# A change to a kernel

A Trainium2 kernel in raw Bass. Each change is traced through the code before it is run; then its result is given, and at the end why.

## The inputs

The reference program's inputs, by name, type and shape:

~~~text
x: float32 [12500, 64]
src: int32 [212500]
dst: int32 [212500]
edge_attr_16: float32 [212500, 16]
L0_gnn_enc_W: float32 [64, 64]
L0_gnn_enc_b: float32 [64]
L0_gnn_msg_W1: float32 [3, 144, 64]
L0_gnn_msg_b1: float32 [3, 64]
L0_gnn_msg_W2: float32 [3, 64, 64]
L0_gnn_msg_b2: float32 [3, 64]
L0_gnn_gru_Wih: float32 [3, 64, 192]
L0_gnn_gru_Whh: float32 [3, 64, 192]
L0_gnn_gru_bih: float32 [3, 192]
L0_gnn_gru_bhh: float32 [3, 192]
L0_gnn_ro_W1: float32 [64, 64]
L0_gnn_ro_b1: float32 [64]
L0_gnn_ro_W2: float32 [64, 64]
L0_gnn_ro_b2: float32 [64]
~~~

## The kernel

This version passes the check below. Parts that the changes do not touch are left out, as marked.

~~~python
import concourse.bass as bass
from concourse import mybir
from contextlib import ExitStack
F32 = mybir.dt.float32
BF16 = mybir.dt.bfloat16
I32 = mybir.dt.int32
U32 = mybir.dt.uint32
ALU = mybir.AluOpType
ACT = mybir.ActivationFunctionType
AX = mybir.AxisListType
LAYERS = 3
HID = 64
EDGE_DIM = 16
NODES = 12500
EDGES = 212500
EDGE_TILES = 8
STEP = EDGE_TILES * 128
STEPS = -(-EDGES // STEP)
WINDOW = 96
KEDGE = WINDOW + 1 + EDGE_DIM
GROUP = 4
GROUPS = STEPS // GROUP
BLOCKS = 2
RUN = EDGE_TILES // BLOCKS
PAIR = 2 * HID
HOT = WINDOW + 2
LOADS = 16 * (1 + GROUP)
REACH = 48
AHEAD = 22
ROWS = BLOCKS * REACH
LOOP_STEPS = 8
LOOPS = STEPS // LOOP_STEPS
CHUNK = 468
CPART = CHUNK // 4
CHUNKS = -(-NODES // CHUNK)
LOOPED = CHUNKS - 1
HALF = LOOP_STEPS // 2
NPAD = CHUNKS * CHUNK
NWIN = NPAD + WINDOW
MAX_PASSES = NODES // WINDOW + 1
LAST_NODES = NODES - (CHUNKS - 1) * CHUNK
LAST_PARTS = -(-LAST_NODES // 8) * 2
NLAST = (CHUNKS - 1) * CHUNK + LAST_PARTS * 4
END_PARTS = 96
END = NLAST - 2 * END_PARTS
SPANS = [(c * CHUNK, CHUNK // 4, 4) for c in range(CHUNKS - 1)] + [((CHUNKS - 1) * CHUNK, (END - (CHUNKS - 1) * CHUNK) // 4, 4), (END, END_PARTS, 2)]
FAST_CHUNKS = len(SPANS)
END_STAGES = [[(FAST_CHUNKS - 1, j) for j in range(LOOP_STEPS)],
              [(FAST_CHUNKS - 1, 0), (FAST_CHUNKS - 2, 5), (FAST_CHUNKS - 1, 1), (FAST_CHUNKS - 1, 2), (FAST_CHUNKS - 2, 6),
               (FAST_CHUNKS - 1, 3), (FAST_CHUNKS - 1, 4), (FAST_CHUNKS - 2, 7), (FAST_CHUNKS - 1, 5), (FAST_CHUNKS - 1, 6), (FAST_CHUNKS - 1, 7)]]
GATHER_SLOTS = LOOP_STEPS
LAST_EDGES = EDGES - (STEPS - 1) * STEP
LAST_TILES = -(-LAST_EDGES // 128)
LAST_ROWS = LAST_EDGES - (LAST_TILES - 1) * 128
assert STEPS == GROUP * GROUPS and LAST_TILES == RUN + 1
SHORT = 16 * (EDGE_TILES - LAST_TILES)
CREDIT = GATHER_SLOTS
ROW_SLOTS = 4
PAIRS = CHUNKS // 2
X_PIECES = [(0, 1), (1, 4), (4, 9), (9, 14)]
ENC_PAIRS = PAIRS + 1
RANGES_AFTER = 10
WEIGHTS = 16
ONES = 6
assert CHUNKS == 2 * PAIRS + 1 and LOOPED == LOOPS
GRU_OPS = 6
NORM_OPS = 9
EPS = 1e-5
def build(nc, io):
    with ExitStack() as ctx:
        def sb(name, shape, dt=F32):
            return ctx.enter_context(nc.sbuf_tensor(name, shape, dt))
        def sem(name):
            return ctx.enter_context(nc.semaphore(name))
        p_tab = [nc.dram_tensor(f"p_tab{l}", [NPAD, HID], F32).ap() for l in range(LAYERS)]
        q_tab = [nc.dram_tensor(f"q_tab{l}", [NWIN, HID], F32).ap() for l in range(LAYERS)]
        rel_tab = nc.dram_tensor("rel_tab", [BLOCKS, STEPS * 128], F32).ap()
# ... lines 78 to 130 left out
        apart = sb("apart", [128, 1])
        state = sb("state", [128, NWIN])
        sums = sb("sums", [128, NWIN + 4])
        x_halves = sums[:, 0:ENC_PAIRS * CHUNK]
        idx_all = sb("idx_all", [128, STEPS, EDGE_TILES], U32)
        idx = [sb(f"idx{h}", [128, HALF, EDGE_TILES], U32) for h in range(2)]
# ... lines 137 to 159 left out
        folds = sb("folds", [128, BLOCKS, PAIR])
        counts_all = sb("counts", [128, 2 * CHUNK], BF16)
        counts = [counts_all[:, s * GROUP * BLOCKS * 34:(s + 1) * GROUP * BLOCKS * 34].rearrange("p (b c) -> p b c", c=34) for s in range(2)]
        chunk = counts_all[:].bitcast(F32)[:, 0:CHUNK]
        chunk_sum = sb("chunk_sum", [128, CHUNK])
        zr = sb("zr", [128, CHUNK])
        n_hi = sb("n_hi", [128, CHUNK])
        zdiff = sb("zdiff", [128, CHUNK])
        h_next = sb("h_next", [128, CHUNK])
        spots = zdiff[0:STEPS // 2, 0:2 * STEPS].rearrange("p (k s) -> p k s", k=2)
        units = h_next[:, 0:128]
        rn, npre, diff = n_hi[0:HID, :], zdiff[0:HID, :], h_next[0:HID, :]
        stage = sb("stage", [CPART, 2, 4, HID])
        enc_stage = [p_src_all[0:CPART, 4 + 2 * s:6 + 2 * s].rearrange("p a g f -> p (a g f)").rearrange(
            "p (h t j f) -> p h t j f", h=2, t=2, j=4) for s in range(2)]
        hid = sb("hid", [HID + 1, CHUNK])
        x_rows = sb("x_rows", [CPART, 4, HID])
        y = sb("y", [CPART, 4, HID])
# ... lines 178 to 186 left out
        bank = [ctx.enter_context(nc.psum_tensor(f"bank{i}", [128, 512], F32)) for i in range(5)]
# ... lines 188 to 190 left out
        work_ps = ctx.enter_context(nc.psum_tensor("work_ps", [128, 3 * EDGE_TILES * HID], F32))
# ... lines 192 to 199 left out
        spots_ps = sum_ps[:, 256:256 + HOT]
        row_ps = sum_ps[:, 256 + HOT:257 + HOT]
        count_ps = sum_ps[0:34, 128:128 + WINDOW]
        consts = sem("consts")
        dst_in = sem("dst_in")
        steps_in = sem("steps_in")
        weights_in = sem("weights_in")
        extremes = sem("extremes")
        reduced = sem("reduced")
        ranges_ps = sem("ranges_ps")
        setup = sem("setup")
        vw_ps = sem("vw_ps")
        vw_sb = sem("vw_sb")
        zero_rows = sem("zero_rows")
        zeroed = sem("zeroed")
        cleared = sem("cleared")
        sums_clear = sem("sums_clear")
        state_in = sem("state_in")
        bias_ready = sem("bias_ready")
        enc_bias_ps = sem("enc_bias_ps")
        enc_bias = sem("enc_bias")
        idx_all_in = sem("idx_all_in")
        first_in = sem("first_in")
        first_done = sem("first_done")
        rel_stored = sem("rel_stored")
        apart_done = sem("apart_done")
        prepared = sem("prepared")
        edges_in = [sem(f"edges_in{s}") for s in range(2)]
        rows_in = [sem(f"rows_in{s}") for s in range(2)]
        ahead_in = [sem(f"ahead_in{s}") for s in range(2)]
        windows_clear = sem("windows_clear")
        shifted = sem("shifted")
        ranged = sem("ranged")
        bias_rows = sem("bias_rows")
        hot_t_made = sem("hot_t_made")
        mixed = sem("mixed")
        with_edge = sem("with_edge")
# ... lines 237 to 268 left out
        enc_ps = sem("enc_ps")
        enc_h = sem("enc_h")
        gates_ps = sem("gates_ps")
        zr_ready = sem("zr_ready")
# ... lines 273 to 284 left out
        def done(k):
            return k + (CREDIT + 1)
        def slot_free(k, slots=2):
            return k + (CREDIT + 1 - slots)
        def single_free(k):
            return k + CREDIT
        def arrivals(k, s, each, slots=2):
            return (k - s) * (each // slots) + each
        def cols(c):
            return bass.ds(c * CHUNK, CHUNK)
        def before(l, c):
            return c + l * CHUNKS
        def stored_before(l, c):
            return 32 * (c + CHUNKS * l + ENC_PAIRS // 2)
        def all_stored(eng, l, chunks=CHUNKS):
            eng.wait_ge(stored[0], 32 * (chunks * l + ENC_PAIRS // 2))
            if l == 0:
                eng.wait_ge(stored[1], 32 * (ENC_PAIRS // 2))
        def enc_rows(table, i):
            rows = table.rearrange("(c p j) f -> p c (j f)", p=CPART, j=4)
            return rows[:, i::ENC_PAIRS]
        def settle(eng):
            eng.sem_inc(pace, 1)
        def load_flags(eng):
            eng.wait_ge(windows, 1)
            return (eng.value_load(flags[0:1, 0:1], min_val=1, max_val=MAX_PASSES),
                    eng.value_load(flags[0:1, 1:2], min_val=0, max_val=STEPS + MAX_PASSES))
        def run_slow(eng, l, passes, lead=None, front=None, back=None, trail=None, chunk_begin=None,
                     chunk_stage=None, end_pass=None, end_passes=None):
            k0 = 0 if l == 0 else passes * (l * STEPS)
            last = k0 + passes * STEPS - 1
            def part(what, i, k, g, j):
                if what:
                    n = i * LOOP_STEPS + j
                    what(l, n, k + n, (g[0] + n, g[1]), j % GATHER_SLOTS)
            def round_of_steps(i, k, g, first=False, final=False):
                for j in range(LOOP_STEPS):
                    if j + 2 < LOOP_STEPS or not final:
                        part(lead, i, k, g, j + 2)
                    if j + 1 < LOOP_STEPS or not final:
                        part(front, i, k, g, j + 1)
                    if j or not first:
                        part(trail, i, k, g, j - 1)
                    part(back, i, k, g, j)
            with eng.Fori(0, passes) as w:
                k = k0 + w * STEPS
                part(lead, 0, k, (0, 0), 0)
                part(lead, 0, k, (0, 0), 1)
                part(front, 0, k, (0, 0), 0)
                round_of_steps(0, k, (0, 0), first=True)
                with eng.Fori(1, LOOPS - 1) as i:
                    round_of_steps(i, k, (0, 0))
                round_of_steps(LOOPS - 1, k, (0, 0), final=True)
                part(trail, LOOPS - 1, k, (0, 0), LOOP_STEPS - 1)
                if end_pass:
                    end_pass(l, w, k + (STEPS - 1))
            if end_passes:
                end_passes(l)
            if chunk_stage:
                with eng.Fori(0, LOOPED) as c:
                    chunk_begin(l, c)
                    for j in range(LOOP_STEPS):
                        chunk_stage(l, j, c, last)
                chunk_begin(l, LOOPED)
                for j in range(LOOP_STEPS):
                    chunk_stage(l, j, LOOPED, last)
        def chunk_stages(m):
            i, j = m // LOOP_STEPS, m % LOOP_STEPS
            if i == 0:
                return []
            if i < LOOPS - 1:
                return [(i - 1, j)]
            if j < HALF:
                return [(i - 1, 2 * j), (i - 1, 2 * j + 1)]
            return ([(i, 0), (i, 1), (i, 2)], [(i, 3), (i, 4), (i, 5)], [(i, 6), (i, 7), (i + 1, 0), (i + 1, 1), (i + 1, 2)],
                    [(i + 1, 3), (i + 1, 4)])[j - HALF]
        def last_of(l, c):
            return l * STEPS + (8 * c + 7 if c < LOOPS - 1 else STEPS - HALF - 1 if c == LOOPS - 1 else
                                STEPS - HALF if c == LOOPS else STEPS - 1)
        def nth(l, c):
            return c + l * FAST_CHUNKS
        def wide(c):
            return SPANS[c][1] * SPANS[c][2]
        def span_rows(table, c):
            at, p, each = SPANS[c]
            return table[at:at + p * each].rearrange("(p j) f -> p j f", j=each)
        def nodes_of(c):
            return slice(SPANS[c][0], SPANS[c][0] + wide(c))
        def results_of(c):
            return (bank[0] if c == LOOPS else n_ps)[0:SPANS[c][1], 0:SPANS[c][2] * HID]
        def group_bases(eng, kind, g):
            return nc.values_load_multi_w_load_instructions(
                base_i[0:1, GROUP * g:GROUP * (g + 1)], engines=(kind,), min_val=0, max_val=NODES,
                skip_runtime_bounds_check_because="base_i is a destination, at most NODES")[1]
        def parts(c):
            return LAST_PARTS if isinstance(c, int) and c == CHUNKS - 1 else CPART
        def chunk_rows(table, c, n=CPART):
            rows = table.rearrange("(c p j) f -> c p j f", p=CPART, j=4)
            return rows[bass.ds(c, 1), 0:n].rearrange("o p j f -> (o p) j f")
        enc_ps_of = [(sum_ps, zr_ps), (n_ps, pq_ps)]
        def pq_view(ps, n=CPART):
            return ps[0:n, :].rearrange("p (j t f) -> p j t f", j=4, t=2)
        block = ctx.enter_context(nc.Block())
        @block.sync
        def _(sp):
            sp.dma_start(enc_wt[HID:128], io["enc_wt"]).then_inc(enc_in, 16)
            sp.dma_start(w1_nodes[HID:128], io["w1_nodes"]).then_inc(enc_in, 16)
            for q in range(len(X_PIECES)):
                piece = slice(X_PIECES[q][0] * CHUNK, X_PIECES[q][1] * CHUNK)
                sp.dma_start(x_halves[:, piece], io["x_halves"][:, piece]).then_inc(x_in[q], 16)
            sp.dma_start(dst_steps, io["dst_steps"]).then_inc(steps_in, 16)
# ... lines 396 to 398 left out
            for i in range(ENC_PAIRS):
                halves = 2 if i + ENC_PAIRS < CHUNKS else 1
                sp.wait_ge(enc_staged, i + 1)
                settle(sp)
                for t, table in enumerate((p_tab[0], q_tab[0][0:NPAD, :])):
                    sp.dma_start(enc_rows(table, i), enc_stage[i % 2][:, 0:halves, t].rearrange("p h j f -> p h (j f)")).then_inc(stored[i % 2], 16)
            sp.wait_ge(first_done, 1)
# ... lines 406 to 408 left out
            sp.wait_ge(zeroed, 1)
            sp.dma_start(q_tab[0][NPAD:NWIN, :], zeros[0:WINDOW, 0:HID]).then_inc(zero_rows, 16)
            for l in range(1, LAYERS):
                sp.dma_start(q_tab[l][NLAST:NWIN, :].rearrange("(p j) f -> p j f", j=2),
                             zeros[0:(NWIN - NLAST) // 2, 0:2 * HID].rearrange("p (j f) -> p j f", j=2)).then_inc(zero_rows, 16)
            passes, slow = load_flags(sp)
            def lead(l, m, k, g, s):
                if s % HALF == 0:
                    h = s // HALF
                    sp.wait_ge(added, done(k) - (HALF + 1))
                    settle(sp)
                    sp.dma_start(idx[h][:], io["src"][:, bass.ds(m, HALF), :]).then_inc(idx_in[h], 16)
            def front(l, m, k, g, s):
                s = s % 2
                if isinstance(m, int) and m == 0:
                    all_stored(sp, l)
                sp.wait_ge(combined, slot_free(k))
                settle(sp)
                sp.dma_start(pick[s][WINDOW + 1:KEDGE, :].rearrange("f (t p) -> f t p", p=128),
                             io["edge_s"][bass.ds(m, 1)].rearrange("o (t f) p -> f (o t) p", f=EDGE_DIM)).then_inc(edge_in[s], 16)
                base = sp.value_load(base_i[0:1, bass.ds(m, 1)], min_val=0, max_val=NODES)
                sp.dma_start(source[0:WINDOW, l, s, :], q_tab[l][bass.ds(base, WINDOW), :]).then_inc(edge_in[s], 16)
            def end_pass(l, w, k):
                sp.sem_inc(pass_read, 1)
                sp.wait_ge(windows, (passes + 1) * l + w + 2)
                settle(sp)
            def end_passes(l):
                sp.wait_ge(windows, (passes + 1) * (l + 1) + 1)
                settle(sp)
            def chunk_begin(l, c):
                pass
            def chunk_stage(l, j, c, last):
                if l == LAYERS - 1 and j == 2:
                    sp.wait_ge(norm, c * NORM_OPS + 1)
                    settle(sp)
                    sp.dma_start(x_rows[0:parts(c)], chunk_rows(io["x_pad"], c, parts(c))).then_inc(xr_in, 16)
            sp.wait_ge(cleared, ONES)
            sp.wait_ge(zero_rows, 16 * LAYERS)
            sp.wait_ge(rel_stored, 16 * BLOCKS)
            def group_inputs(n, g):
                if n >= 2:
                    sp.wait_ge(mixed, GROUP * (n - 1))
                sp.dma_start(attrs[n % 2], io["edge_k"][g].rearrange("q (s p) -> q s p", p=128)).then_inc(edges_in[n % 2], 16)
                wide = GROUP * 128
                for b in range(BLOCKS):
                    sp.dma_start(hot_rows[n % 2][REACH * b:REACH * (b + 1), :],
                                 rel_tab[b:b + 1, wide * g:wide * (g + 1)].to_broadcast([REACH, wide])).then_inc(rows_in[n % 2], 16)
            def group_windows(l, n, g):
                bases = group_bases(sp, mybir.EngineType.SP, g)
                for j in range(GROUP):
                    here = q_tab[l][bass.ds(bases[j], REACH), :]
                    pairs = bass.AP(here.tensor, here.offset, [[HID, REACH], [1, PAIR]])
                    sp.dma_start(windows_of[GROUP * (n % 2) + j][0:REACH, 0:PAIR], pairs).then_inc(edges_in[n % 2], 16)
            def shift_counts(c):
                sp.wait_ge(kept, last_of(0, c) + 1)
                first = max(SPANS[c][0], 1)
                end = nodes_of(c).stop
                sp.dma_start(state[34:35, first:end], state[33:34, first - 1:end - 1]).then_inc(shifted, 16)
            def fast_rows(c):
                if c:
                    sp.wait_ge(norm, (c - 1) * NORM_OPS + 1)
                sp.dma_start(x_rows[0:SPANS[c][1], 0:SPANS[c][2]], span_rows(io["x_pad"], c)).then_inc(xr_in, 16)
            with sp.If(slow == 0):
                sp.wait_ge(windows_clear, 1)
                for l in range(LAYERS):
                    n0 = GROUPS * l
                    for g in range(2):
                        group_inputs(n0 + g, g)
                    if l == 1:
                        shift_counts(FAST_CHUNKS - 1)
                    all_stored(sp, l, FAST_CHUNKS)
                    for g in range(2):
                        group_windows(l, n0 + g, g)
                    for g in range(2, GROUPS):
                        group_inputs(n0 + g, g)
                        group_windows(l, n0 + g, g)
                        if l == LAYERS - 1 and g % 2:
                            fast_rows(g // 2 - 1)
                        if l == 0 and g % 2:
                            shift_counts(g // 2 - 1)
                    if l == 0:
                        shift_counts(LOOPED - 1)
                        shift_counts(LOOPED)
                for c in range(GROUPS // 2 - 1, FAST_CHUNKS):
                    fast_rows(c)
            with sp.Else():
                for l in range(LAYERS):
                    run_slow(sp, l, passes, lead, front, None, None, chunk_begin, chunk_stage, end_pass, end_passes)
        @block.gpsimd
        def _(pool):
            nc.gpsimd.memset(ident[:], 1.0).then_inc(consts, 1)
            nc.gpsimd.iota(iota_i[:], pattern=[[1, HOT]], base=-1, channel_multiplier=0)
            nc.gpsimd.iota(row_i[:], pattern=[[0, 1]], base=0, channel_multiplier=1)
            final = (LOOPS - 1) * LOOP_STEPS
            nc.gpsimd.iota(stair_i[:, 0:final], pattern=[[CHUNK, LOOPS - 1], [0, LOOP_STEPS]], base=0, channel_multiplier=0)
            for first, end, node in ((final, final + HALF, (LOOPS - 1) * CHUNK), (final + HALF, final + HALF + 1, LOOPS * CHUNK),
                                     (final + HALF + 1, STEPS, END)):
                nc.gpsimd.iota(stair_i[:, first:end], pattern=[[0, end - first]], base=node, channel_multiplier=0)
            nc.gpsimd.iota(rungs_i[:], pattern=[[WINDOW, MAX_PASSES]], base=0, channel_multiplier=0)
# ... lines 508 to 529 left out
            for n, rows in enumerate(ones):
                if n:
                    pool.wait_ge(cleared, n)
                nc.gpsimd.memset(rows, 1.0).then_inc(cleared, 1)
            nc.gpsimd.memset(state[0:HID, :], 0.0).then_inc(cleared, 1)
            passes, slow = load_flags(pool)
            def lead(l, m, k, g, s):
                h = s // HALF
                if s % HALF == 0:
                    pool.wait_ge(idx_in[h], arrivals(k, s, 16, LOOP_STEPS))
                pool.wait_ge(added, slot_free(k, GATHER_SLOTS))
                settle(pool)
                short = isinstance(m, int) and m == STEPS - 1
                for t in range(LAST_TILES if short else EDGE_TILES):
                    rows = LAST_ROWS if short and t == LAST_TILES - 1 else 128
                    pool.indirect_dma_start(
                        out=p_src[s][0:rows, t, :], out_offset=None, in_=p_tab[l][0:NODES, :],
                        in_offset=bass.IndirectOffsetOnAxis(ap=idx[h][0:rows, s % HALF, t:t + 1], axis=0)).then_inc(gathered[s], 16)
            def end_pass(l, w, k):
                pool.wait_ge(added, done(k))
                settle(pool)
                each = 16 * EDGE_TILES * STEPS // GATHER_SLOTS
                pool.inc_swdge_sem(gathered, [each] * (GATHER_SLOTS - 1) + [each - SHORT], mode="sub")
                pool.sem_inc(pass_read, 1)
# ... lines 554 to 571 left out
        def _(pe):
# ... lines 573 to 611 left out
            def lead(l, m, k, g, s):
                s = s % 2
                pe.wait_ge(hot_t_ready, done(k))
                pe.wait_ge(pick_ready, single_free(k))
                for g in range(EDGE_TILES):
                    last = nc.tensor.transpose(hott_ps[0:WINDOW, g * 128:(g + 1) * 128], hot_t[s][:, g, :], ident[:])
                last.then_inc(flipped, 1)
            def front(l, m, k, g, s):
                s = s % 2
                pe.wait_ge(pick_ready, done(k))
                pe.wait_ge(edge_in[s], arrivals(k, s, 32))
                pe.wait_ge(added, slot_free(k))
                for g in range(EDGE_TILES):
                    last = nc.tensor.matmul(pre_ps[s][:, g, :], pick[s][0:KEDGE, g * 128:(g + 1) * 128],
                                            source[0:KEDGE, l, s, :], start=True, stop=True)
                last.then_inc(combined, 1)
            def back(l, m, k, g, s):
                s = s % 2
                pe.wait_ge(hot_ready, done(k))
                pe.wait_ge(msg_ready, done(k))
                pe.wait_ge(summed, single_free(k))
                for g in range(EDGE_TILES):
                    last = nc.tensor.matmul(sum_ps[0:HID + 1, 0:WINDOW], msg[s][:, g, :], hot[s][:, g, :],
                                            start=(g == 0), stop=(g == EDGE_TILES - 1))
                last.then_inc(scattered, 1)
            def chunk_begin(l, c):
                n, w = before(l, c), 4 * parts(c)
                pe.wait_ge(chunk_h_in, n + 1)
                if l == LAYERS - 1:
                    pe.wait_ge(hid_ready, c + 1)
                if l == 0:
                    settle(pe)
                    nc.tensor.matmul(n_ps[HID:128, 0:w], enc_w[HID:128, :], chunk[HID:128, 0:w],
                                     start=True, stop=True).then_inc(enc_ps, 1)
                    pe.wait_ge(enc_h, c + 1)
                for ps, g in ((zr_ps, 0), (n_ps, 2 * HID)):
                    nc.tensor.matmul(ps[:, 0:w], gate_w[HID:128, l, g:g + 128], chunk[HID:128, 0:w], start=True, stop=False)
            def chunk_stage(l, j, c, last):
                n, w = before(l, c), 4 * parts(c)
                if j == 0:
                    pe.wait_ge(chunk_in, n + 1)
# ... lines 653 to 655 left out
                if j == 3:
                    pe.wait_ge(gru, GRU_OPS * (n + 1) + 1)
                    if l < LAYERS - 1:
                        pe.wait_ge(staged, n + 1)
                        hn = h_next[:, 0:w].rearrange("q (p j) -> q j p", j=4)
                        for q in range(4):
                            end = nc.tensor.matmul(pq_ps[0:parts(c), q * 128:(q + 1) * 128], hn[HID:128, q, :],
                                                   w1_nodes[HID:128, l + 1, :], start=True, stop=True)
                        end.then_inc(projected, 1)
# ... lines 665 to 668 left out
                if j == 4 and l == LAYERS - 1:
# ... lines 670 to 672 left out
                    for q in range(4):
                        end = nc.tensor.matmul(pq_ps[0:parts(c), q * HID:(q + 1) * HID], hv[:, q, :], ro_w2b[:],
                                               start=True, stop=True)
                    end.then_inc(y_ps, 1)
            def mix(k):
                l, m, n, s = k // STEPS, k % STEPS, k // GROUP, k % GROUP
                if s == 0:
                    pe.wait_ge(edges_in[n % 2], LOADS * (n // 2 + 1))
                    pe.wait_ge(ahead_in[n % 2], 16 * GROUP * (n // 2 + 1))
                    pe.wait_ge(hot_t_made, n + 1)
                if m == 0:
                    pe.wait_ge(bias_rows, 48 * (l + 1))
                nc.tensor.matmul(edge_ps[k % 2], attrs[n % 2][:, s, :], w1_edges[:, l, :], start=True, stop=True)
                nc.tensor.matmul(node_ps[k % 2], hot_rows[n % 2][0:ROWS + 1, s * 128:(s + 1) * 128],
                                 windows_of[k % (2 * GROUP)][0:ROWS + 1, :], start=True, stop=True).then_inc(mixed, 1)
            def spread_step(k):
                l, n, s = k // STEPS, k // GROUP, k % GROUP
                pe.wait_ge(folded, k + 1)
                if l == 0:
                    for b in range(BLOCKS):
                        nc.tensor.matmul(count_ps, counts[n % 2][:, s * BLOCKS + b, :], hot_ones[n % 2][:, s * BLOCKS + b, 1:WINDOW + 1],
                                         start=(b == 0), stop=(b == BLOCKS - 1))
                for b in range(BLOCKS):
                    last = nc.tensor.matmul(fold_ps, folds[:, b, :], hot_all[n % 2][:, s * BLOCKS + b, 1:WINDOW + 1],
                                            start=(b == 0), stop=(b == BLOCKS - 1))
                last.then_inc(spread_out, 1)
            def early_gates(l, c):
                pe.wait_ge(staged, min(nth(l, c), (LAYERS - 1) * FAST_CHUNKS))
                if l == LAYERS - 1:
                    pe.wait_ge(hid_ready, c)
                for ps, g in ((zr_ps, 0), (n_ps, 2 * HID)):
                    nc.tensor.matmul(ps[:, 0:wide(c)], gate_w[:, l, g:g + 128], state[:, nodes_of(c)], start=True, stop=False)
            def late_gates(l, c):
                w = wide(c)
                if l == 0:
                    pe.wait_ge(staged, nth(l, c))
                    pe.wait_ge(enc_h, LOOPS + 1)
                pe.wait_ge(chunk_in, nth(l, c) + 1)
                for ps, g in ((zr_ps, 0), (n_ps, 2 * HID)):
                    end = nc.tensor.matmul(ps[:, 0:w], sum_w[:, l, g:g + 128], chunk_sum[:, 0:w], start=(l == 0), stop=(l > 0))
                if l == 0:
                    pe.wait_ge(shifted, 16 * (c + 1))
                    for ps, g in ((zr_ps, 0), (n_ps, 2 * HID)):
                        end = nc.tensor.matmul(ps[:, 0:w], gate_w[:, l, g:g + 128], state[:, nodes_of(c)], start=False, stop=True)
                end.then_inc(gates_ps, 1)
            def fast_chunk(l, c, j):
                n, w, here, (_, p, each) = nth(l, c), wide(c), nodes_of(c), SPANS[c]
                if j == 0:
                    if n:
                        pe.wait_ge(staged, min(n, (LAYERS - 1) * FAST_CHUNKS))
                    if l == LAYERS - 1 and c:
                        pe.wait_ge(norm, (c - 1) * NORM_OPS + 4)
                    if l == 0:
                        first, end = here.start, NLAST if c == LOOPS else here.stop
                        nc.tensor.matmul(n_ps[HID:128, 0:end - first], enc_w[HID:128, :], state[HID:128, first:end],
                                         start=True, stop=True).then_inc(enc_ps, 1)
                        pe.wait_ge(enc_h, c + 1)
                        pe.wait_ge(shifted, 16 * (c + 1))
                    pe.wait_ge(chunk_in, n + 1)
                    for ps, g in ((zr_ps, 0), (n_ps, 2 * HID)):
                        nc.tensor.matmul(ps[:, 0:w], gate_w[:, l, g:g + 128], state[:, here], start=True, stop=False)
                        end = nc.tensor.matmul(ps[:, 0:w], sum_w[:, l, g:g + 128], chunk_sum[:, 0:w], start=False, stop=True)
                    end.then_inc(gates_ps, 1)
                if j == 3:
                    pe.wait_ge(gru, GRU_OPS * (n + 1))
                    if l < LAYERS - 1:
                        hn = state[:, here].rearrange("q (p j) -> q j p", j=each)
                        for q in range(each):
                            end = nc.tensor.matmul(zr_ps[0:p, q * PAIR:(q + 1) * PAIR], hn[HID:128, q, :],
                                                   w1_nodes[HID:128, l + 1, :], start=True, stop=True)
                        end.then_inc(projected, 1)
                    else:
                        nc.tensor.matmul(zr_ps[0:HID, 0:w], ro_w1[HID:128, :], state[HID:128, here],
                                         start=True, stop=True).then_inc(hid_ps, 1)
                if j == 4 and l == LAYERS - 1:
                    pe.wait_ge(hid_ready, c + 1)
                    hv = hid[:, 0:w].rearrange("q (p j) -> q j p", j=each)
                    for q in range(each):
                        end = nc.tensor.matmul(results_of(c)[:, q * HID:(q + 1) * HID], hv[:, q, :], ro_w2b[:],
                                               start=True, stop=True)
                    end.then_inc(y_ps, 1)
            with pe.If(slow == 0):
                pe.wait_ge(state_in, 16)
                for l in range(LAYERS):
                    k0 = l * STEPS
                    mix(k0)
                    for m in range(STEPS):
                        if m:
                            spread_step(k0 + m - 1)
                        if m + 1 < STEPS:
                            mix(k0 + m + 1)
                        for c, j in chunk_stages(m):
                            fast_chunk(l, c, j)
                    if l:
                        early_gates(l, FAST_CHUNKS - 1)
                    spread_step(k0 + STEPS - 1)
                    late_gates(l, FAST_CHUNKS - 1)
                    for j in (3, 4):
                        fast_chunk(l, FAST_CHUNKS - 1, j)
            with pe.Else():
                pe.sem_inc(flipped, CREDIT)
# ... lines 774 to 780 left out
                        pe.wait_ge(staged, CHUNKS * l + 1)
                    run_slow(pe, l, passes, lead, front, back, None, chunk_begin, chunk_stage)
        @block.scalar
        def _(act):
            act.wait_ge(w1_ps, 1)
            act.wait_ge(zeroed, 2)
            for h in range(2):
                half = slice(h * HID, (h + 1) * HID)
                last = nc.scalar.copy(enc_w1[half, h, :], pq_ps[half, 0:2 * HID])
            last.then_inc(w1_sb, 1)
            for i in range(ENC_PAIRS):
                act.wait_ge(enc_projected, i + 1)
                if i >= 2:
                    act.wait_ge(stored[i % 2], 32 * (i // 2))
                for b, ps in enumerate(enc_ps_of[i % 2]):
                    last = nc.scalar.copy(enc_stage[i % 2][:, :, :, 2 * b:2 * b + 2, :].rearrange("p h t j f -> p j h t f"),
                                          ps[0:CPART, :].rearrange("p (j h t f) -> p j h t f", j=2, h=2, t=2))
                last.then_inc(enc_staged, 1)
            act.dma_start(state[HID:128, 0:NPAD], io["x_t"]).then_inc(state_in, 16)
            act.wait_ge(setup, 1)
            for l in range(LAYERS):
                act.wait_ge(vw_ps, l + 1)
                nc.scalar.copy(sum_w[:, l, 0:3 * HID], zr_ps[:, 0:3 * HID])
                nc.scalar.copy(gate_w[WINDOW - HID:HID, l, 0:3 * HID], n_ps[WINDOW - HID:HID, 0:3 * HID])
                nc.scalar.copy(count_w[HID:HID + 1, l, :], n_ps[HID:HID + 1, 0:3 * HID]).then_inc(vw_sb, 1)
            passes, slow = load_flags(act)
            act.wait_ge(cleared, ONES)
            act.wait_ge(bias_ready, 1)
            act.wait_ge(state_in, 16)
            def lead(l, m, k, g, s):
                s = s % 2
                act.wait_ge(flipped, done(k))
                act.wait_ge(combined, slot_free(k))
                nc.scalar.copy(pick[s][0:WINDOW, :], hott_ps[0:WINDOW, :]).then_inc(pick_ready, 1)
            def back(l, m, k, g, s):
                s = s % 2
                act.wait_ge(added, done(k))
                act.wait_ge(scattered, slot_free(k))
                nc.scalar.activation(msg[s][:, :, 0:HID], pre[s][:], ACT.Relu).then_inc(msg_ready, 1)
            def chunk_begin(l, c):
                n, w = before(l, c), 4 * parts(c)
                act.wait_ge(gru, n * GRU_OPS + 1)
                if l:
                    act.wait_ge(h_kept, CHUNKS * l + 1)
                settle(act)
                nc.scalar.copy(chunk[HID:128, 0:w], state[HID:128, bass.ds(c * CHUNK, w)]).then_inc(chunk_h_in, 1)
            def chunk_stage(l, j, c, last):
                n, w = before(l, c), 4 * parts(c)
                if j == 0:
                    act.wait_ge(summed, done(last))
                    settle(act)
                    nc.scalar.copy(chunk_sum[0:HID + 1, 0:w], sums[0:HID + 1, bass.ds(c * CHUNK, w)]).then_inc(chunk_in, 1)
                if j == 1:
                    act.wait_ge(gates_ps, n + 1)
# ... lines 835 to 838 left out
                if j == 3 and l < LAYERS - 1:
                    act.wait_ge(gru, GRU_OPS * (n + 1) + 1)
                    settle(act)
                    nc.scalar.copy(state[HID:128, bass.ds(c * CHUNK, w)], h_next[HID:128, 0:w]).then_inc(h_kept, 1)
                if j == 4 and l < LAYERS - 1:
                    act.wait_ge(projected, n + 2)
                    act.wait_ge(stored[0], stored_before(l, c))
                    nc.scalar.copy(stage[0:parts(c)].rearrange("p t j f -> p j t f"), pq_view(pq_ps, parts(c))).then_inc(staged, 1)
                    act.wait_ge(staged, n + 2)
                    act.dma_start(chunk_rows(p_tab[l + 1], c, parts(c)), stage[0:parts(c), 0]).then_inc(stored[0], 16)
                    act.dma_start(chunk_rows(q_tab[l + 1][0:NPAD, :], c, parts(c)), stage[0:parts(c), 1]).then_inc(stored[0], 16)
                if j == 4 and l == LAYERS - 1:
                    act.wait_ge(hid_ps, c + 2)
                    act.wait_ge(norm, c * NORM_OPS + 1)
                    nc.scalar.activation(hid[0:HID, 0:w], zr_ps[0:HID, 0:w], ACT.Relu, bias=ro_b1[:]).then_inc(hid_ready, 1)
                if j == 6 and l == LAYERS - 1:
                    act.wait_ge(norm, c * NORM_OPS + 8)
                    nc.scalar.activation(sd[0:parts(c)], veps[0:parts(c)], ACT.Sqrt).then_inc(sd_ready, 1)
                if j == 7 and l == LAYERS - 1:
                    act.wait_ge(norm, (c + 1) * NORM_OPS + 1)
                    if isinstance(c, int) and c == CHUNKS - 1:
                        whole = LAST_NODES // 64 * 16
                        rows = io["out"][c * CHUNK:NODES, :].rearrange("(p j) f -> p j f", j=4)
                        act.dma_start(rows[0:whole], y_out[0:whole]).then_inc(out_done, 16)
                        act.dma_start(rows[whole:], y_out[whole:LAST_NODES // 4]).then_inc(out_done, 16)
                    else:
                        act.dma_start(chunk_rows(io["out"][0:(CHUNKS - 1) * CHUNK, :], c), y_out[:]).then_inc(out_done, 16)
            def fast_chunk(l, c, j):
                n, w, (at, p, each) = nth(l, c), wide(c), SPANS[c]
# ... lines 868 to 901 left out
            def windows_ahead(l, n, g):
                bases = group_bases(act, mybir.EngineType.Activation, g)
                for j in range(GROUP):
                    here = q_tab[l][bass.ds(bases[j] + AHEAD, REACH), :]
                    pairs = bass.AP(here.tensor, here.offset, [[HID, REACH], [1, PAIR]])
                    act.dma_start(windows_of[GROUP * (n % 2) + j][REACH:ROWS, PAIR:2 * PAIR], pairs).then_inc(ahead_in[n % 2], 16)
            with act.If(slow == 0):
# ... lines 909 to 918 left out
                    for g in range(2):
                        windows_ahead(l, GROUPS * l + g, g)
                    for m in range(STEPS):
                        if m % GROUP == 0 and GROUP <= m < STEPS - GROUP:
                            g = m // GROUP + 1
                            act.wait_ge(mixed, GROUP * (GROUPS * l + g - 1))
                            windows_ahead(l, GROUPS * l + g, g)
                        for c, j in chunk_stages(m):
                            fast_chunk(l, c, j)
                    for c, j in END_STAGES[l == LAYERS - 1]:
                        fast_chunk(l, c, j)
                act.wait_ge(out_done, 16 * (FAST_CHUNKS + 1))
            with act.Else():
                for credit in (pick_ready, msg_ready):
                    act.sem_inc(credit, CREDIT)
                for credit in (staged, h_kept, hid_ready):
                    act.sem_inc(credit, 1)
                act.sem_inc(out_done, 16)
                act.wait_ge(vw_sb, LAYERS)
                nc.scalar.copy(sum_w[HID:HID + 1, :, 0:3 * HID], count_w[HID:HID + 1]).then_inc(vw_sb, 1)
                for l in range(LAYERS):
                    run_slow(act, l, passes, lead, None, back, None, chunk_begin, chunk_stage)
                act.wait_ge(out_done, 16 * (CHUNKS + 2))
        @block.vector
        def _(dve):
            nc.vector.memset(zeros[:], 0.0).then_inc(zeroed, 1)
            nc.vector.memset(gate_w[:], 0.0)
            nc.vector.memset(sum_w[:], 0.0).then_inc(setup, 1)
            nc.vector.memset(enc_w1[0:HID, 1, :], 0.0)
            nc.vector.memset(enc_w1[HID:128, 0, :], 0.0).then_inc(zeroed, 1)
            nc.vector.memset(enc_b_last[HID:128, :], 0.0).then_inc(enc_bias, 1)
            nc.vector.memset(units, 1.0)
            nc.vector.memset(sums[:, ENC_PAIRS * CHUNK:], 0.0).then_inc(sums_clear, 1)
            dve.wait_ge(consts, 2)
            dve.wait_ge(steps_in, 16)
            blocks = dst_steps.rearrange("p j (b e) -> p j b e", b=BLOCKS)
            nc.vector.tensor_reduce(block_low[:], blocks, AX.X, ALU.min)
            nc.vector.tensor_reduce(block_high[:], blocks, AX.X, ALU.max).then_inc(ranged, 1)
            nc.vector.memset(outside_n[:], 0.0)
# ... lines 958 to 999 left out
            def link(op):
                chain[0] += 1
                op.then_inc(setup, 1)
                dve.wait_ge(setup, chain[0])
# ... lines 1004 to 1031 left out
            for i in range(2):
                nc.vector.memset(sums[:, ENC_PAIRS // 2 * CHUNK * i:ENC_PAIRS // 2 * CHUNK * (i + 1)], 0.0).then_inc(sums_clear, 1)
            dve.wait_ge(enc_bias_ps, 1)
            for s in range(2):
# ... lines 1036 to 1040 left out
            def rel_of(m):
                return rel[:, bass.ds(m, 1), :].rearrange("p o g -> p (o g)").unsqueeze(2).to_broadcast([128, EDGE_TILES, WINDOW])
            node = iota_ps.unsqueeze(1).to_broadcast([128, EDGE_TILES, WINDOW])
            def lead(l, m, k, g, s):
                s = s % 2
                dve.wait_ge(flipped, slot_free(k))
                nc.vector.tensor_tensor(hot_t[s][:], rel_of(m), node, ALU.is_equal).then_inc(hot_t_ready, 1)
            def front(l, m, k, g, s):
                s = s % 2
                dve.wait_ge(scattered, slot_free(k))
                nc.vector.tensor_tensor(hot[s][:], rel_of(m), node, ALU.is_equal).then_inc(hot_ready, 1)
            def back(l, m, k, g, s):
                r, s = s, s % 2
                g, shorts = g
                if isinstance(m, int) and m == STEPS - 1:
                    shorts += 1
                landed = arrivals(g, r, 16 * EDGE_TILES, GATHER_SLOTS)
                dve.wait_ge(gathered[r], landed - SHORT * shorts if r == GATHER_SLOTS - 1 else landed)
                dve.wait_ge(combined, done(k))
                dve.wait_ge(msg_ready, slot_free(k))
                nc.vector.tensor_tensor(pre[s][:], pre_ps[s][:], p_src[r][:], ALU.add).then_inc(added, 1)
            def trail(l, m, k, g, s):
                base = dve.value_load(base_i[0:1, bass.ds(m, 1)], min_val=0, max_val=NODES)
                dve.wait_ge(scattered, done(k))
                dve.wait_ge(summed, single_free(k))
                here = bass.ds(base, WINDOW)
                nc.vector.tensor_tensor(sums[0:HID + 1, here], sum_ps[0:HID + 1, 0:WINDOW], sums[0:HID + 1, here],
                                        ALU.add).then_inc(summed, 1)
            def end_pass(l, w, k):
                dve.wait_ge(hot_ready, done(k))
                dve.wait_ge(pass_read, (passes * l + w + 1) * 2)
                nc.vector.tensor_scalar(rel[:], rel[:], float(-WINDOW), None, ALU.add)
                nc.vector.tensor_scalar(start_f[:], start_f[:], float(WINDOW), None, ALU.add).then_inc(window_step, 1)
                dve.wait_ge(window_step, (passes + 1) * l + w + 1)
                nc.vector.tensor_scalar(base_i[:], start_f[:], float(NODES), None, ALU.min).then_inc(windows, 1)
                dve.wait_ge(windows, (passes + 1) * l + w + 2)
                settle(dve)
            def end_passes(l):
                nc.vector.tensor_tensor(rel[:], dst_i[:], base_all[:].unsqueeze(2).to_broadcast([128, STEPS, EDGE_TILES]), ALU.subtract)
                nc.vector.tensor_copy(start_f[:], base_f).then_inc(window_step, 1)
                nc.vector.tensor_scalar(base_i[:], base_f, float(NODES), None, ALU.min).then_inc(windows, 1)
                dve.wait_ge(windows, (passes + 1) * (l + 1) + 1)
                settle(dve)
            def chunk_begin(l, c):
                w = 4 * parts(c)
                if l == 0:
                    dve.wait_ge(enc_ps, c + 1)
                    nc.vector.tensor_scalar(chunk[HID:128, 0:w], n_ps[HID:128, 0:w], enc_b[HID:128, :], None,
                                            ALU.add).then_inc(enc_h, 1)
            def chunk_stage(l, j, c, last):
                n, w = before(l, c), 4 * parts(c)
                g0 = GRU_OPS * n + 1
                if j == 1:
                    dve.wait_ge(chunk_in, n + 1)
                    dve.wait_ge(summed, done(last))
                    nc.vector.tensor_copy(sums[0:HID + 1, bass.ds(c * CHUNK, w)], zeros[0:HID + 1, 0:w]).then_inc(gru, 1)
                    dve.wait_ge(zr_ready, n + 1)
                    nc.vector.scalar_tensor_tensor(rn[:, 0:w], n_ps[HID:128, 0:w], bias_hn[HID:128, l:l + 1], zr[HID:128, 0:w],
# ... lines 1099 to 1137 left out
            def make_hot(n):
                g = n % GROUPS
                first = rel_first[:, GROUP * g:GROUP * (g + 1), :].rearrange("p s b -> p (s b)").unsqueeze(2).to_broadcast([128, GROUP * BLOCKS, HOT])
                nc.vector.tensor_tensor(hot_all[n % 2][:], first, spots_ps.unsqueeze(1).to_broadcast([128, GROUP * BLOCKS, HOT]), ALU.is_equal)
                if n < GROUPS:
                    runs = masks[:, GROUP * BLOCKS * g:GROUP * BLOCKS * (g + 1)].rearrange("p b j g -> p (b j) g")
                    nc.vector.tensor_reduce(run_counts[:], runs, AX.X, ALU.add).then_inc(counted, 1)
                    dve.wait_ge(counted, n + 1)
                    nc.vector.tensor_copy(counts[n % 2][:, :, 32:34], run_counts[:].rearrange("p (b j) -> p b j", j=2))
            def make_hot_t(n):
                rows = hot_rows[n % 2][0:ROWS, :]
                dve.wait_ge(rows_in[n % 2], 32 * (n // 2 + 1))
                nc.vector.tensor_tensor(rows, rows, row_ps[0:ROWS, :].to_broadcast([ROWS, GROUP * 128]), ALU.is_equal).then_inc(hot_t_made, 1)
            def landed(k):
                m, l = k % STEPS, k // STEPS
                full = l * (STEPS // ROW_SLOTS) + m // ROW_SLOTS + 1
                short = l + (m == STEPS - 1) if m % ROW_SLOTS == (STEPS - 1) % ROW_SLOTS else 0
                return 16 * (EDGE_TILES * full - (EDGE_TILES - LAST_TILES) * short)
            def edge_sums(k):
                m, r = k % STEPS, k % ROW_SLOTS
                rows = p_src[r].rearrange("p t f -> p (t f)")
                dve.wait_ge(gathered[r], landed(k))
                dve.wait_ge(mixed, k + 1)
                nc.vector.tensor_tensor(rows, edge_ps[k % 2], rows, ALU.add).then_inc(with_edge, 1)
                five = [128, BLOCKS, 2, RUN, HID]
                dve.wait_ge(with_edge, k + 1)
                nc.vector.tensor_tensor(
                    both_ps[k % 2].rearrange("p (f b j g) -> p b j g f", b=BLOCKS, j=2, g=RUN),
                    rows.rearrange("p (b g f) -> p b g f", b=BLOCKS, g=RUN).unsqueeze(2).to_broadcast(five),
                    node_ps[k % 2].rearrange("p (b j f) -> p b j f", b=BLOCKS, j=2).unsqueeze(3).to_broadcast(five), ALU.add).then_inc(joined, 1)
            def drop_masked(k):
                m = k % STEPS
                dve.wait_ge(joined, k + 1)
                runs = both_ps[k % 2].rearrange("p (f e) -> p f e", f=HID)
                edge_masks = masks[:, BLOCKS * m:BLOCKS * (m + 1)].rearrange("p b j g -> p (b j g)").unsqueeze(1).to_broadcast([128, HID, 2 * EDGE_TILES])
                nc.vector.scalar_tensor_tensor(runs, runs, 0.0, edge_masks, ALU.max, ALU.mult).then_inc(masked, 1)
            def fold(k):
                dve.wait_ge(masked, k + 1)
                nc.vector.tensor_reduce(folds[:].rearrange("p b (j f) -> p (b j) f", j=2), both_ps[k % 2].rearrange("p (f e g) -> p e f g", g=RUN, f=HID),
                                        AX.X, ALU.add).then_inc(folded, 1)
            def keep(k, base):
                dve.wait_ge(spread_out, k + 1)
                if k < STEPS:
                    here = bass.ds(base, WINDOW)
                    nc.vector.tensor_tensor(state[32:34, here], count_ps[32:34, :], state[32:34, here], ALU.add)
                here = bass.ds(base + 1, WINDOW)
                nc.vector.tensor_tensor(sums[:, here], fold_ps, sums[:, here], ALU.add).then_inc(kept, 1)
            def fast_chunk(l, c, j):
                n, w, here, (at, p, each) = nth(l, c), wide(c), nodes_of(c), SPANS[c]
                g0 = GRU_OPS * n
                if j == 0 and l == 0 and c <= LOOPS:
                    end = NLAST if c == LOOPS else at + w
                    dve.wait_ge(enc_ps, c + 1)
                    nc.vector.tensor_scalar(state[HID:128, at:end], n_ps[HID:128, 0:end - at], enc_b[HID:128, :], None,
                                            ALU.add).then_inc(enc_h, 1)
                if j == 1:
                    dve.wait_ge(chunk_in, n + 1)
# ... lines 1195 to 1200 left out
                if j == 2:
                    dve.wait_ge(n_ready, n + 1)
                    nc.vector.tensor_tensor(n_ps[0:HID, 0:w], state[HID:128, here], n_ps[HID:128, 0:w], ALU.subtract).then_inc(gru, 1)
                    dve.wait_ge(gru, g0 + 4)
                    nc.vector.tensor_tensor(zdiff[HID:128, 0:w], zr[0:HID, 0:w], n_ps[0:HID, 0:w], ALU.mult).then_inc(gru, 1)
                    dve.wait_ge(gru, g0 + 5)
                    nc.vector.tensor_tensor(state[HID:128, here], n_ps[HID:128, 0:w], zdiff[HID:128, 0:w], ALU.add).then_inc(gru, 1)
                if j == 5 and l == LAYERS - 1:
                    n0 = c * NORM_OPS
# ... lines 1210 to 1285 left out
def kernel(**inputs):
# ... lines 1287 to 1291 left out
    def pad(v, n, fill=0):
        out = np.full((n,) + v.shape[1:], fill, v.dtype)
        out[:len(v)] = v
        return out
# ... lines 1296 to 1301 left out
    def gates(v):
        return v.reshape(v.shape[:-1] + (3, HID))[..., [1, 0, 2], :].reshape(v.shape)
# ... lines 1304 to 1338 left out
    io = {}
    for name, v in arrays.items():
# ... lines 1341 to 1344 left out
        io[name] = nc.dram_tensor(f"in_{name}", v.shape, dt, kind="ExternalInput").ap()
    io["out"] = nc.dram_tensor("out", (NODES, HID), F32, kind="ExternalOutput").ap()
# ... lines 1347 to 1350 left out
~~~

## The check

Each version is built for the chip and then run in the instruction-level simulator with its race detector on. The run must end, and the outputs must be finite and agree with the reference within bounds. A version can fail by a data race, a semaphore race, a deadlock, NaN or inf, wrong values, a read of memory that it has not written, or a refusal by the build. The simulator fills memory that was never written with NaN and refuses most reads of bytes that still belong to an earlier tile.

## Change 1, to the kernel above

~~~diff
--- before.py
+++ after.py
@@ -215,6 +215,7 @@
         cleared = sem("cleared")
         sums_clear = sem("sums_clear")
         state_in = sem("state_in")
+        nodes_in = [sem(f"nodes_in{s}") for s in range(2)]
         bias_ready = sem("bias_ready")
         enc_bias_ps = sem("enc_bias_ps")
         enc_bias = sem("enc_bias")
@@ -464,6 +465,11 @@
                 first = max(SPANS[c][0], 1)
                 end = nodes_of(c).stop
                 sp.dma_start(state[34:35, first:end], state[33:34, first - 1:end - 1]).then_inc(shifted, 16)
+            def chunk_nodes(c):
+                if c >= 2:
+                    sp.wait_ge(enc_h, c - 1)
+                here = slice(c * CHUNK, c * CHUNK + 4 * parts(c))
+                sp.dma_start(state[HID:128, here], io["x_t"][:, here]).then_inc(nodes_in[c % 2], 16)
             def fast_rows(c):
                 if c:
                     sp.wait_ge(norm, (c - 1) * NORM_OPS + 1)
@@ -479,6 +485,8 @@
                     all_stored(sp, l, FAST_CHUNKS)
                     for g in range(2):
                         group_windows(l, n0 + g, g)
+                        if l == 0:
+                            chunk_nodes(g)
                     for g in range(2, GROUPS):
                         group_inputs(n0 + g, g)
                         group_windows(l, n0 + g, g)
@@ -486,6 +494,7 @@
                             fast_rows(g // 2 - 1)
                         if l == 0 and g % 2:
                             shift_counts(g // 2 - 1)
+                            chunk_nodes(g // 2 + 1)
                     if l == 0:
                         shift_counts(LOOPED - 1)
                         shift_counts(LOOPED)
@@ -796,7 +805,6 @@
                     last = nc.scalar.copy(enc_stage[i % 2][:, :, :, 2 * b:2 * b + 2, :].rearrange("p h t j f -> p j h t f"),
                                           ps[0:CPART, :].rearrange("p (j h t f) -> p j h t f", j=2, h=2, t=2))
                 last.then_inc(enc_staged, 1)
-            act.dma_start(state[HID:128, 0:NPAD], io["x_t"]).then_inc(state_in, 16)
             act.wait_ge(setup, 1)
             for l in range(LAYERS):
                 act.wait_ge(vw_ps, l + 1)
@@ -806,7 +814,6 @@
             passes, slow = load_flags(act)
             act.wait_ge(cleared, ONES)
             act.wait_ge(bias_ready, 1)
-            act.wait_ge(state_in, 16)
             def lead(l, m, k, g, s):
                 s = s % 2
                 act.wait_ge(flipped, done(k))
@@ -934,8 +941,10 @@
                 for credit in (staged, h_kept, hid_ready):
                     act.sem_inc(credit, 1)
                 act.sem_inc(out_done, 16)
+                act.dma_start(state[HID:128, 0:NPAD], io["x_t"]).then_inc(state_in, 16)
                 act.wait_ge(vw_sb, LAYERS)
                 nc.scalar.copy(sum_w[HID:HID + 1, :, 0:3 * HID], count_w[HID:HID + 1]).then_inc(vw_sb, 1)
+                act.wait_ge(state_in, 16)
                 for l in range(LAYERS):
                     run_slow(act, l, passes, lead, None, back, None, chunk_begin, chunk_stage)
                 act.wait_ge(out_done, 16 * (CHUNKS + 2))
~~~

### Trace

**Step 1. The hunks in order.**
- Names: adds `nodes_in`, a list of two semaphores.
- SP, fast helpers: adds `chunk_nodes(c)`. For c >= 2 it waits on `enc_h`, then loads `io["x_t"]` columns of one chunk into `state[HID:128, here]` and increments `nodes_in[c % 2]` by 16.
- SP, first two groups: calls `chunk_nodes(g)` for g = 0, 1 when l is 0.
- SP, later groups: calls `chunk_nodes(g // 2 + 1)` for odd g when l is 0.
- ACT, prologue: removes the whole-table load of `state[HID:128, 0:NPAD]` that incremented `state_in` by 16.
- ACT, after `act.wait_ge(bias_ready, 1)`: removes `act.wait_ge(state_in, 16)`.
- ACT, `Else` arm: adds the whole-table load with `state_in` plus 16, and a wait on it before `run_slow`.

**Step 2. Constants.** EDGES = 212500 and STEP = 1024 give STEPS = 208. GROUPS = 52 and LOOPS = 26. CHUNK = 468 gives CHUNKS = 27, LOOPED = 26 and NPAD = 12636. LAST_NODES = 12500 - 12168 = 332, LAST_PARTS = 42*2 = 84, NLAST = 12168 + 336 = 12504. SPANS has 26 + 2 = 28 entries, so FAST_CHUNKS = 28. END = 12504 - 192 = 12312.

**Step 3. Do the new loads cover every column that is read?** g = 0, 1 give chunks 0 and 1. Odd g from 3 to 51 give g // 2 + 1 = 2, 3, ..., 26. All 27 chunks are covered once. Chunk 26 has `4 * parts(26)` = 336 columns, 12168 to 12504 = NLAST. The printed fast reads of rows 64 to 127 end at NLAST: `first, end = here.start, NLAST if c == LOOPS else here.stop`. Coverage closes. Source and destination are both 64 rows by the same width, float32 SBUF and DRAM, with partitions from dim 0, so the operands are legal for a DMA issued from SP.

**Step 4. Who waits on `nodes_in`?** The name is created by this change, so no unchanged line can use it, the left-out ones included. The diff adds no wait on it. The fast PE reader at j == 0 issues `nc.tensor.matmul(n_ps[HID:128, 0:end - first], enc_w[HID:128, :], state[HID:128, first:end], ...)` after waits on `staged` and, for l = 2, `norm`; neither speaks of the load. The Trainium skill's DMA page says that data has landed only once the full completion increment has arrived, and no printed line waits for the increment of this chunk's load before this matmul. That is a suspected data race, provided the matmul is reached at all.

**Step 5. Who waits on `state_in` now?** The printed waits are the new one in the ACT `Else` arm and, on PE:

`with pe.If(slow == 0):`
`    pe.wait_ge(state_in, 16)`

No hunk touches that line. The hunk headers confirm it: the offset is +9 after the SP hunks, and the next hunk, in ACT, starts at 796 and 805, again +9. Nothing in the PE block is altered.

**Step 6. Who increments `state_in` on the fast path?** The one printed increment was the ACT prologue load, which is gone. Its replacement stands after `with act.Else():`. Every engine takes `slow` from the same `flags[0:1, 1:2]`. With slow == 0, PE takes its `If` arm and ACT skips its `Else` arm, so the semaphore remains at 0 and PE waits for 16. Could an unseen line add to it? If one did, the former count would have exceeded the 16 of the single load, and waiting for 16 would not have meant that the load had landed. Nothing printed suggests such a line.

**Step 7. Follow the hang with numbers.** PE stops before `mix(0)`, so `mixed` stays 0.
- SP runs `group_inputs` for n = 0 and 1, which have no `mixed` wait, then `group_windows(0, 0, 0)`, `chunk_nodes(0)`, `group_windows(0, 1, 1)`, `chunk_nodes(1)`. The two new loads write columns 0 to 468 and 468 to 936. At g = 2, `group_inputs(2, 2)` waits for `mixed` >= 4 and stops.
- ACT runs `windows_ahead` for two groups, then at m = 4 has g = 2 and waits for `mixed` >= 4, unless an unprinted wait stops it earlier.
- DVE in `edge_sums(0)` waits for `mixed` >= 1 and never gets it.
No engine has a path that raises `state_in`, so the wait is permanent.

**Step 8. Can something fail before the hang?** The two loads that run write partitions 64 to 127 of `state`. The Pool memset is `state[0:HID, :]`, which is disjoint, and SP also waits for `cleared` >= ONES. The count rows 32 to 34 are disjoint as well. PE never reaches the matmul of step 4, so that missing wait is not exercised. `chunk_nodes(2)` waits for `enc_h` >= 1 and comes after g = 3, which SP never reaches, so two loads never share `nodes_in[0]`. No semaphore race appears through a waiter, because there is none.

**Step 9. The slow path.** With slow nonzero, ACT issues the whole load, then waits for 16 before `run_slow`. There `chunk_begin` copies `state[HID:128, ...]` into `chunk`. That order holds: the wait follows the load on the same sequencer and the copy follows the wait. The load now comes after `act.wait_ge(cleared, ONES)`, which does no harm. PE's `Else` arm is partly left out (lines 774 to 780). This path looks sound, but the kernel is built around the fast one, and windows of 96 rows over about 60 nodes per step (12500 / 208) suit it when edges are sorted by destination. How `slow` is computed is left out.

**Step 10. The removed ACT wait on the fast path.** ACT's printed fast lines do not read rows 64 to 127 of `state`; lines 868 to 901 and 909 to 918 are left out. It does not matter to the verdict, since PE is stopped regardless.

**Step 11. Weighing.** Two faults stand. The unmet `pe.wait_ge(state_in, 16)` in the fast arm is certain on every schedule and is met before PE's first fast matmul. The missing wait on `nodes_in` would be a data race, but it lies behind that wait. The forecast is a deadlock: PE waits for a `state_in` increment that now exists only in the other arm, and SP, ACT and DVE wait for `mixed`.

Verdict before the run: it deadlocks (chance of passing: 2 in 100).

### Result

The version deadlocked.

~~~text
DeadlockException: Deadlock detected!
simulate(): machine quiescent with 9 timeline(s) still parked — deadlock:
  Core 0: PE waits for ACT, ACT waits for PE.
  The program has branches, so an instruction said to be still to come may never run.
  Core 0: PE is stuck at I-25376 (EventSemaphore, just before kernel.py:694): state_in (Sem114) is 0 and must be >= 16. ACT I-40786 (DMACopy, kernel.py:944) would add 16, but comes 2098 instructions after I-33832, where ACT is stuck.
  Core 0: ACT is stuck at I-33832 (TensorLoad, kernel.py:377): mixed (Sem137) is 0 and must be >= 4. PE I-25379 (Matmult, kernel.py:695) would add 1, but comes 3 instructions after I-25376, where PE is stuck; 623 more instructions would add to it.
  Core 0: SP is stuck at I-219 (DMACopy, kernel.py:452): mixed (Sem137) is 0 and must be >= 4. PE I-25379 (Matmult, kernel.py:695) would add 1, but comes 3 instructions after I-25376, where PE is stuck; 623 more instructions would add to it.
  Core 0: PL is stuck at I-7519 (RegisterMove, just before kernel.py:573): joined (Sem139) is 0 and must be >= 1. DVE I-42060 (TensorTensor, kernel.py:1173) would add 1, but comes 1 instruction after I-42058, where DVE is stuck; 623 more instructions would add to it.
  Core 0: DVE is stuck at I-42058 (TensorTensor, kernel.py:1170): mixed (Sem137) is 0 and must be >= 1. PE I-25379 (Matmult, kernel.py:695)
~~~

## Trying a fix

Steps 5 to 7 found this deadlock: PE I-25376 needs state_in >= 16, whose only printed increment is in ACT's Else arm; SP, ACT and DVE then lack mixed. Step 4 names the companion fault, the missing nodes_in wait, so the whole-table wait must become one per chunk.

~~~diff
--- before.py
+++ after.py
@@ -733,4 +733,5 @@
                         pe.wait_ge(norm, (c - 1) * NORM_OPS + 4)
                     if l == 0:
+                        pe.wait_ge(nodes_in[c % 2], 16 * (c // 2 + 1))
                         first, end = here.start, NLAST if c == LOOPS else here.stop
                         nc.tensor.matmul(n_ps[HID:128, 0:end - first], enc_w[HID:128, :], state[HID:128, first:end],
@@ -762,5 +763,4 @@
                     end.then_inc(y_ps, 1)
             with pe.If(slow == 0):
-                pe.wait_ge(state_in, 16)
                 for l in range(LAYERS):
                     k0 = l * STEPS
~~~

Chunk c is the (c // 2 + 1)th load on its semaphore. Load c + 2 waits for enc_h >= c + 1, which follows PE's wait for load c, so counts cannot mix. Chunk 26 covers the last two spans. The first mix still waits on edges_in, whose windows follow all_stored, so encoder PSUM reads stay ordered. Left-out lines that relied on state_in are the remaining risk. Chance of passing: 90 in 100.

The patched version passed the check.

The pass confirms that both hunks together end the hang and give the race detector nothing to report; the patched version was not run on a chip. It cures the fault and keeps the per-chunk loads; nothing of the change is given up. Neither hunk was tested alone, so the run does not show that the `nodes_in` wait is needed. The slow arm was not seen to run.

## Why change 1 failed

The deciding rule comes from the code: a wait that a run reaches needs its increments on a path that is taken in the same run and does not itself depend on that wait. Before the change, ACT issued its whole-table load ahead of the branch, so the count rose whichever arm was taken, and PE's one wait on the fast path also ordered PE's later reads of `state[HID:128, ...]` after the load.

A chip would hang too; the Trainium skill's page on debugging hangs names unsatisfiable semaphore waits as a cause.

The trace in hindsight. The forecast was right. Steps 5 and 6 decided it: PE's wait is untouched while the increment moved to the other arm. Recounted, 208 steps, 28 spans and the `mixed` thresholds 4, 4 and 1 hold.

Step 6's doubt about an unseen increment is settled by `state_in` at 0. Step 9's guess that the run is fast, with `slow` computed out of view, is settled by PE being stuck in that arm. Its view of the slow path rests partly on left-out lines and was not run. Step 7 leaves out Pool, which the message shows waiting for `joined`. Step 4 lists a `norm` wait for l = 2 before the encoder matmul, but that matmul is issued only at l = 0, where no `norm` wait applies, and chunk 0 has no `staged` wait either; its finding of a missing wait stands.

Step 4's missing wait was never reached in the failing run. The patched version supplies it: PE's new wait reaches 16 * 14 = 224 for chunk 26, the fourteenth even chunk. Each reuse of a `nodes_in` semaphore is ordered as well, since SP issues chunk c + 2 only after `enc_h` >= c + 1, which comes after PE's wait for chunk c.

To carry over. When a load and its semaphore increment move into one arm of a branch, check every engine's waits on that semaphore in the other arm, and check that the semaphore of the replacement load is waited on before the first read.
